# A change to a kernel

A Trainium2 kernel in raw Bass. Each change is traced through the code before it is run; then its result is given, and at the end why.

## The inputs

From the reference program:

~~~python
kernel_name = 'mk_vit_tower_d1_tok_img256_r4_9300f0'
~~~

The reference program's inputs, by name, type and shape:

~~~text
x: float32 [4, 1, 1024, 64]
L0_tok_d_gamma_batched: float32 [1024, 1024]
L0_tok_Wq: float32 [64, 64]
L0_tok_bq: float32 [64]
L0_tok_Wk: float32 [64, 64]
L0_tok_bk: float32 [64]
L0_tok_Wv: float32 [64, 64]
L0_tok_bv: float32 [64]
L0_tok_Wo: float32 [64, 64]
L0_tok_bo: float32 [64]
L0_tok_prelu_a: float32 []
L0_attn_Wx: float32 [64, 128]
L0_attn_bx: float32 [128]
L0_attn_Wbc: float32 [64, 256]
L0_attn_bbc: float32 [256]
L0_attn_Wd: float32 [64, 128]
L0_attn_bd: float32 [128]
L0_attn_Wy: float32 [128, 64]
L0_attn_by: float32 [64]
L0_ffn_gate_w: float32 [64, 16]
L0_ffn_gate_b: float32 [16]
L0_ffn_w1: float32 [16, 64, 128]
L0_ffn_w2: float32 [16, 64, 128]
L0_ffn_w3: float32 [16, 128, 64]
~~~

## The kernel

This version passes the check below. Parts that the changes do not touch are left out, as marked.

~~~python
from contextlib import ExitStack
import concourse.bass as bass
from concourse import mybir
F32 = mybir.dt.float32
F32R = mybir.dt.float32r
BF16 = mybir.dt.bfloat16
I32 = mybir.dt.int32
ALU = mybir.AluOpType
ACT = mybir.ActivationFunctionType
AX_X = mybir.AxisListType.X
PE_ENGINE = mybir.EngineType.PE
P = 128
NB, T, D = 4, 1024, 64
CH = 128
NE, HID = 16, 128
HALVES, UNITS = 2, 4
BH = NB // HALVES
CW = T // 2
JT = T // P
UT = BH * CW // P
HT = 2 * UT
STEPS = JT
BLOCKS = BH * T * 2 // P + NE
GB = 4
GROUPS = BLOCKS // GB
EPS = 1e-5
ZEROINGS = 4
LAST_TILES = 4
COMBINES = HT // LAST_TILES
Q0, K0, X0, B0, C0, D0, G0, V0, WCOLS = 0, 128, 256, 384, 512, 640, 768, 784, 848
BQ, BK, BX, BB, BC, BD, PRELU, BO, NVEC = 0, 1, 2, 3, 4, 5, 6, 7, 8
RY, RG, RV, NROW = 0, 64, 80, 144
VW, VB, VO, VCOLS = 0, 128, 256, 320
K_Y = 1
K_NORM1 = 2
K_TURN1 = 7
K_SSM = 8
K_OUT = 14
K_NORM2 = 14
K_TURN2 = 19
K_GATE = 20
K_CHOOSE = 21
K_COUNT = 22
K_PLACE = 23
K_OWNER = 24
UB = STEPS * BH
MIX_BEATS = UNITS * UB
BEATS = MIX_BEATS + K_OWNER + 1
PROJ_BEAT = 4
HELPED = 2
W12_HIGH_BEATS = [36, 38, MIX_BEATS + 4, MIX_BEATS + 6]
W12_LOW_BEATS = [MIX_BEATS + 1, MIX_BEATS + 2, MIX_BEATS + 8, MIX_BEATS + 9]
SLOT_BUFS = 4
def build_layer(nc, xT, dgT, wproj, vecs, rows, wvo, wy, w12, w3, out):
    with ExitStack() as ctx:
        def sb(name, shape, dt=F32):
            return ctx.enter_context(nc.sbuf_tensor(name, shape, dt))
        def sem(name):
            return ctx.enter_context(nc.semaphore(name))
        slots_dram = [nc.dram_tensor(f"slots{h}", [BLOCKS * P, 2 * D], F32).ap() for h in range(HALVES)]
        results_dram = [nc.dram_tensor(f"results{h}", [BLOCKS * P, D], F32).ap() for h in range(HALVES)]
        x_raw = sb("x_raw", [P, NB * T])
        x_parts = sb("x_parts", [P, BH * T], F32R)
        qk = sb("qk", [P, HALVES, 3, BH * T], F32R)
        dg = sb("dg", [P, 2, JT, CW])
        v = sb("v", [P, HALVES, BH, JT, D])
        mixed = sb("mixed", [P, 2, BH, CW])
        ret = sb("ret", [P, CW])
        h = sb("h", [P, HALVES, HT, D])
        centered = sb("centered", [P, 2, UT, D])
        squares = sb("squares", [P, 2, UT, D])
        normed = squares
        prelu_neg = squares[:, 0]
        stats = sb("stats", [P, 2, 5, UT])
        ssm_rows = sb("ssm_rows", [P, UT, 2 * D])
        ffn_rows = sb("ffn_rows", [P, HALVES, HT, 2 * D])
        ssm_in = sb("ssm_in", [P, BH, CW], F32R)
        gate_in = sb("gate_in", [P, BH, CW], F32R)
        keep = sb("keep", [P, 2, CW])
        take = sb("take", [P, 2, CW])
        xb = sb("xb", [P, 2, CW])
        cb = sb("cb", [P, 2, CW])
        drive = take
        state = sb("state", [P, BH, 2, CW])
        read = cb
        w_raw = mixed[:, :, :, :].rearrange("p a b n -> p (a b n)")[:, 0:WCOLS]
        w_hi = sb("w_hi", [P, WCOLS], F32R)
        w_lo = sb("w_lo", [P, WCOLS], F32R)
        gate_w = sb("gate_w", [P, 2 * NE], F32R)
        vec = sb("vec", [P, NVEC])
        neg_bd = sb("neg_bd", [P, 1])
        eps = sb("eps", [P, 1])
        row = sb("row", [P, NROW])
        wy_sb = sb("wy_sb", [P, D])
        ident = sb("ident", [P, P])
        before = sb("before", [P, P], BF16)
        ones = sb("ones", [P, P], BF16)
        rank_of = sb("rank_of", [P, NE])
        not_first = sb("not_first", [P, NE, HT])
        ones16 = sb("ones16", [P, NE])
        block_no = sb("block_no", [1, BLOCKS])
        iota_i = sb("iota_i", [P, BLOCKS], I32)
        zeros = sb("zeros", [P, 256])
        logits = sb("logits", [P, HT, NE])
        best = sb("best", [P, HALVES, 2, HT])
        top = sb("top", [P, 2, HT, NE])
        r_a, slot = (x_raw[:, k * HT * NE:(k + 1) * HT * NE].rearrange("p (i e) -> p i e", e=NE) for k in range(2))
        counts, counts_to = (x_raw[:, k * HT * NE:(k + 1) * HT * NE].rearrange("p (e i) -> p e i", i=HT)
                             for k in range(2, 4))
        r_b = sb("r_b", [P, HT])
        chosen = sb("chosen", [P, HT, NE], BF16)
        n_int = sb("n_int", [P, NE], I32)
        n_blocks = sb("n_blocks", [P, NE])
        blocks_to = sb("blocks_to", [P, NE])
        first_slot = sb("first_slot", [P, NE])
        offset = counts_to
        slot_f = sb("slot_f", [P, HT, 2])
        slot_i = sb("slot_i", [P, HALVES, HT, 2], I32)
        owner = x_raw[0:1, 4 * HT * NE:4 * HT * NE + BLOCKS * NE].rearrange("p (n e) -> p n e", e=NE)
        owner_f = sb("owner_f", [1, BLOCKS])
        owner_i = sb("owner_i", [1, HALVES, BLOCKS], I32)
        diff = sb("diff", [P, HALVES, HT])
        expd = sb("expd", [P, HALVES, HT])
        den = sb("den", [P, HALVES, HT])
        weight = sb("weight", [P, HALVES, HT, 2])
        place = dg[:, :, :, :].rearrange("p a j t -> p (a j t)")
        wide, narrow = 2 * GB * P, 2 * GB * D
        def over_dg(at, size, c):
            return place[:, at:at + size].rearrange("p (s n c) -> p s n c", s=2, c=c)
        silu = over_dg(0, wide, HID)
        act = over_dg(wide, wide, HID)
        act_t = over_dg(2 * wide, wide, P)
        slots = place[:, 3 * wide:5 * wide].rearrange("p (s n c) -> p s n c", s=SLOT_BUFS, c=2 * D)
        res = over_dg(5 * wide, narrow, D)
        w3_sb = place[:, 5 * wide + narrow:5 * wide + narrow + NE * D]
        slots_t = qk[:, 0, 2, 0:wide].rearrange("p (s n c) -> p s n c", s=2, c=P)
        w12_hi = qk[:, 0, 0:2, :].rearrange("p a n -> p (a n)")
        w12_lo = qk[:, 1, 0:2, :].rearrange("p a n -> p (a n)")
        w12_stage = x_raw[:, BH * T:NB * T].rearrange("p (s n) -> p s n", s=2)
        back_v = x_raw[:, :].rearrange("p (h i k d) -> p h i k d", h=HALVES, k=2, d=D)
        wvo_sb = mixed[0:D, 1, 1, 0:VCOLS]
        bb = ssm_rows[:, :, :].rearrange("p i c -> p (i c)").rearrange("p (s n) -> p s n", s=2)
        ring = ctx.enter_context(nc.psum_tensor("ring", [P, 4, CW], F32))
        acc = ctx.enter_context(nc.psum_tensor("acc", [P, CW], F32))
        bank5 = ctx.enter_context(nc.psum_tensor("bank5", [P, CW], F32))
        bank6 = ctx.enter_context(nc.psum_tensor("bank6", [P, CW], F32))
        bank7 = ctx.enter_context(nc.psum_tensor("bank7", [P, CW], F32))
        ld_w, ld_vec, ld_wo, ld_wy, ld_w3 = (sem(f"ld_{n}") for n in ("w", "vec", "wo", "wy", "w3"))
        ld_w12 = [sem(f"ld_w12_{i}") for i in range(4)]
        ld_x = [sem(f"ld_x{i}") for i in range(NB)]
        ld_dg = [sem(f"ld_dg{i}") for i in range(8)]
        zeroed = sem("zeroed")
        consts_pool = sem("consts_pool")
        consts = sem("consts")
        w_split_hi, w_split = sem("w_split_hi"), sem("w_split")
        x_high, x_split = sem("x_high"), sem("x_split")
        proj_done, proj_high, proj_free = sem("proj_done"), sem("proj_high"), sem("proj_free")
        scores_done, mixed_done, pv_done, ret_done = sem("scores_done"), sem("mixed_done"), sem("pv_done"), sem("ret_done")
        gate_w_done = sem("gate_w_done")
        vo_done, bb_done, b_done = sem("vo_done"), sem("bb_done"), sem("b_done")
        y_done, y_read = sem("y_done"), sem("y_read")
        center = [sem("center1"), sem("center2")]
        squared = [sem("squared1"), sem("squared2")]
        var_done = [sem("var1"), sem("var2")]
        std_done = [sem("std1"), sem("std2")]
        norm_done = [sem("norm1"), sem("norm2")]
        high_done = [sem("high1"), sem("high2")]
        rows_done = [sem("rows1"), sem("rows2")]
        turned = [sem("turned1"), sem("turned2")]
        in_done = [sem("in1"), sem("in2")]
        db_done, xc_done, sig_done, bx_done = sem("db_done"), sem("xc_done"), sem("sig_done"), sem("bx_done")
        xb_done, cb_done = sem("xb_done"), sem("cb_done")
        u_done, scan_done, read_done = sem("u_done"), sem("scan_done"), sem("read_done")
        by_done, wy_done, h2_done = sem("by_done"), sem("wy_done"), sem("h2_done")
        gate_done, logits_done = sem("gate_done"), sem("logits_done")
        chosen_done, count_done, count_read = sem("chosen_done"), sem("count_done"), sem("count_read")
        slot_done, owner_done, diff_done, exp_done = sem("slot_done"), sem("owner_done"), sem("diff_done"), sem("exp_done")
        w12_hi_done, w12_lo_done = sem("w12_hi_done"), sem("w12_lo_done")
        scattered = [sem(f"scattered{i}") for i in range(HALVES)]
        ld_slots = [sem(f"ld_slots{i}") for i in range(SLOT_BUFS)]
        sturned, sin_done = sem("sturned"), sem("sin_done")
        hid_done, silu_done, act_done = sem("hid_done"), sem("silu_done"), sem("act_done")
        aturned, ain_done = sem("aturned"), sem("ain_done")
        res_done, res_read = sem("res_done"), sem("res_read")
        stored = [sem("stored0"), sem("stored1")]
        gathered = [sem(f"gathered{i}") for i in range(HALVES * COMBINES)]
# ... lines 187 to 190 left out
        def unit_of(u):
            return u // 2, u % 2
        def load_of_dg(th, j):
            return ld_dg[4 * th + j // 2]
        def proj_bank(hh, use):
            return ring[:, use % 4, :] if hh == 0 else (bank5, bank6, bank7)[use % 3][:, :]
        def unit_h(u):
            hh, c = unit_of(u)
            return h[:, hh, c * UT:(c + 1) * UT, :]
        def rows_of(which, u):
            hh, c = unit_of(u)
            return ssm_rows[:, :, :] if which == 0 else ffn_rows[:, hh, c * UT:(c + 1) * UT, :]
        def row_of(c0, n, shape):
            return row[:, c0:c0 + n].unsqueeze(1).broadcast_to(shape)
        def add_by(eng, u):
            eng.wait_ge(center[0], u + 1)
            if u >= 1:
                eng.wait_ge(by_done, u)
            eng.tensor_tensor(unit_h(u), unit_h(u), row_of(RY, D, [P, UT, D]), ALU.add).then_inc(by_done, 1)
        def norm_low(eng, which, u):
            eng.wait_ge(high_done[which], u + 1)
            if u >= 1:
                eng.wait_ge(rows_done[which], u)
            eng.tensor_tensor(rows_of(which, u)[:, :, D:2 * D], normed[:, which], rows_of(which, u)[:, :, 0:D],
                              ALU.subtract).then_inc(rows_done[which], 1)
        def ssm_bx(eng, u, b):
            w = 2 * u + b
            eng.wait_ge(bb_done, w + 1)
            eng.wait_ge(xb_done, w + 1)
            if w >= 1:
                eng.wait_ge(bx_done, w)
            eng.tensor_tensor(xb[:, w % 2, :], bb[:, b, :], xb[:, w % 2, :], ALU.mult).then_inc(bx_done, 1)
        def ssm_read(eng, u, b):
            w = 2 * u + b
            eng.wait_ge(scan_done, w + 1)
            eng.wait_ge(cb_done, w + 1)
            if w >= 1:
                eng.wait_ge(read_done, w)
            eng.tensor_tensor(read[:, b, :], state[:, b, u % 2, :], cb[:, w % 2, :], ALU.mult).then_inc(read_done, 1)
        @block.sync
        def _(sp):
            sp.dma_start(w_raw[:, 0:V0], wproj).then_inc(ld_w, 16)
            sp.dma_start(wvo_sb, wvo).then_inc(ld_wo, 16)
            def load_x(b):
                for r in (0, D):
                    sp.dma_start(x_raw[r:r + D, b * T:(b + 1) * T], xT[b]).then_inc(ld_x[b], 16)
# ... lines 237 to 255 left out
            for i in range(4):
                if i >= 2:
                    sp.wait_ge(w12_lo_done, i - 1)
                for r in (0, D):
                    sp.dma_start(w12_stage[r:r + D, i % 2, :], w12[:, i * 1024:(i + 1) * 1024]).then_inc(ld_w12[i], 16)
            sp.wait_ge(mixed_done, MIX_BEATS)
            sp.dma_start(w3_sb[:, :], w3).then_inc(ld_w3, 16)
            def load_slots(hh, g):
                n = hh * GROUPS + g
                if g == 0:
                    sp.wait_ge(scattered[hh], 16 * 2 * HT)
                if n >= SLOT_BUFS:
                    sp.wait_ge(sturned, n - SLOT_BUFS + 1)
                sp.dma_start(slots[:, n % SLOT_BUFS, :, :],
                             slots_dram[hh][g * GB * P:(g + 1) * GB * P, :]
                             .rearrange("(n p) c -> p n c", p=P)).then_inc(ld_slots[n % SLOT_BUFS], 16)
            def store_results(hh, g):
                n = hh * GROUPS + g
                sp.wait_ge(res_read, n + 1)
                sp.dma_start(results_dram[hh][g * GB * P:(g + 1) * GB * P, :]
                             .rearrange("(n p) c -> p n c", p=P), res[:, n % 2, :, :]).then_inc(stored[n % 2], 16)
            for hh in range(HALVES):
                for g in range(GROUPS + SLOT_BUFS):
                    if g < GROUPS:
                        load_slots(hh, g)
                    if g >= SLOT_BUFS:
                        store_results(hh, g - SLOT_BUFS)
            for hh in range(HALVES):
                for m in range(COMBINES):
                    sp.wait_ge(combined, hh * COMBINES + m + 1)
                    for bb in range(BH):
                        t0 = m * LAST_TILES // BH
                        nt = LAST_TILES // BH
                        sp.dma_start(
                            out[hh * BH + bb, t0 * P:(t0 + nt) * P, :].rearrange("(t p) d -> p t d", p=P),
                            h[:, hh, :, :].rearrange("p (t b) d -> p t b d", b=BH)[:, t0:t0 + nt, bb, :]
                        ).then_inc(out_done, 16)
            sp.wait_ge(out_done, 16 * HALVES * COMBINES * BH)
        @block.gpsimd
        def _(pool):
            n = [0]
            def link(ins):
                n[0] += 1
                ins.then_inc(consts_pool, 1)
                pool.wait_ge(consts_pool, n[0])
            link(pool.memset(zeros[:, :], 0.0))
            link(pool.memset(ident[:, :], 0.0))
            link(pool.affine_select(out=ident[:, :], in_=ident[:, :], compare_op=ALU.not_equal, fill=1.0,
                                    base=0, pattern=[[-1, P]], channel_multiplier=1))
            link(pool.memset(ones[:, :], 1.0))
            link(pool.affine_select(out=before[:, :], in_=ones[:, :], compare_op=ALU.is_gt, fill=0.0,
                                    base=0, pattern=[[1, P]], channel_multiplier=-1))
            link(pool.memset(eps[:, :], EPS))
            link(pool.memset(ones16[:, :], 1.0))
            link(pool.memset(not_first[:, :, :], 1.0))
            link(pool.memset(not_first[:, :, 0:1], 0.0))
            link(pool.iota(iota_i[:, 0:NE], [[-1, NE]], NE, 0))
            link(pool.tensor_copy(rank_of[:, :], iota_i[:, 0:NE]))
            link(pool.iota(iota_i[:, :], [[1, BLOCKS]], 0, 0))
            pool.tensor_copy(block_no[:, :], iota_i[0:1, :]).then_inc(consts, 1)
            for b in range(BH, NB):
                pool.wait_ge(x_high, b + 1)
                pool.wait_ge(x_split, b)
                c = slice(b % BH * T, (b % BH + 1) * T)
                pool.tensor_tensor(x_parts[D:P, c], x_raw[D:P, b * T:(b + 1) * T], x_parts[D:P, c],
                                   ALU.subtract).then_inc(x_split, 1)
            for m in range(BEATS):
                for u in range(HELPED):
                    k = m - (u + 1) * UB
                    if k == K_NORM1 + 2:
                        add_by(pool, u)
                    if k == K_NORM1 + 3:
                        norm_low(pool, 0, u)
                    if k in (K_SSM + 1, K_SSM + 3):
                        ssm_bx(pool, u, (k - K_SSM) // 2)
                    if k in (K_SSM + 2, K_SSM + 4):
                        ssm_read(pool, u, (k - K_SSM) // 2 - 1)
                    if k == K_NORM2 + 3:
                        norm_low(pool, 1, u)
            def scatter(hh):
                pool.wait_ge(zeroed, 16 * HALVES * ZEROINGS)
                pool.wait_ge(rows_done[1], 2 * hh + 2)
                pool.wait_ge(slot_done, hh + 1)
                for i in range(HT):
                    for k in range(2):
                        pool.indirect_dma_start(
                            out=slots_dram[hh], out_offset=bass.IndirectOffsetOnAxis(ap=slot_i[:, hh, i, k:k + 1], axis=0),
                            in_=ffn_rows[:, hh, i, :], in_offset=None).then_inc(scattered[hh], 16)
            def gather(hh):
                n0 = hh * GROUPS
                for s in range(2):
                    pool.wait_ge(stored[s], 16 * ((n0 + GROUPS) // 2))
                if hh == 0:
                    pool.wait_ge(w12_lo_done, 4)
                    pool.wait_ge(owner_done, HALVES)
                for m in range(COMBINES):
                    for i in range(m * LAST_TILES, (m + 1) * LAST_TILES):
                        for k in range(2):
                            pool.indirect_dma_start(
                                out=back_v[:, hh, i, k, :], out_offset=None, in_=results_dram[hh],
                                in_offset=bass.IndirectOffsetOnAxis(ap=slot_i[:, hh, i, k:k + 1], axis=0)
                            ).then_inc(gathered[hh * COMBINES + m], 16)
            scatter(0)
            scatter(1)
            gather(0)
            gather(1)
        @block.scalar
        def _(s):
            def projections(hh, uses):
                for use in uses:
                    b, kind, th = (use - 2) // 4, (use - 2) % 4 // 2, use % 2
                    s.wait_ge(proj_done, 10 * hh + use + 1)
                    dst = qk[:, hh, 1 if kind == 0 else 0, b * T + th * CW:b * T + (th + 1) * CW]
                    s.activation(dst, proj_bank(hh, use), ACT.Identity,
                                 bias=vec[:, (BK if kind == 0 else BQ):(BK if kind == 0 else BQ) + 1]).then_inc(proj_high, 1)
            def norm_squares(which, u):
                s.wait_ge(center[which], u + 1)
                if u >= 1:
                    s.wait_ge(rows_done[which], u)
                s.activation(squares[:, which], centered[:, which], ACT.Square).then_inc(squared[which], 1)
            def norm_std(which, u):
                s.wait_ge(var_done[which], u + 1)
                s.activation(stats[:, which, 3, :], stats[:, which, 2, :], ACT.Sqrt, scale=1.0 / D,
                             bias=eps[:, 0:1]).then_inc(std_done[which], 1)
            def norm_high(which, u):
                s.wait_ge(norm_done[which], u + 1)
                if which == 0 and u >= 1:
                    s.wait_ge(turned[0], 2 * u)
                    s.wait_ge(bx_done, 2 * u)
                s.activation(rows_of(which, u)[:, :, 0:D].bitcast(F32R), normed[:, which], ACT.Copy).then_inc(high_done[which], 1)
            def take_turned(which, u):
                dst = ssm_in if which == 0 else gate_in
                for b in range(BH):
                    s.wait_ge(turned[which], 2 * u + b + 1)
                    if u >= 1:
                        if which == 0:
                            s.wait_ge(xc_done, 2 * u)
                        else:
                            s.wait_ge(gate_done, u)
                    s.activation(dst[:, b, :], (bank6, bank7)[b][:, :], ACT.Copy).then_inc(in_done[which], 1)
            def sigmoids(u, b):
                w = 2 * u + b
                s.wait_ge(db_done, w + 1)
                if w >= 2:
                    s.wait_ge(scan_done, w - 1)
                s.activation(take[:, w % 2, :], bank6[:, :], ACT.Sigmoid, bias=vec[:, BD:BD + 1]).then_inc(sig_done, 1)
                s.activation(keep[:, w % 2, :], bank6[:, :], ACT.Sigmoid, scale=-1.0, bias=neg_bd[:, 0:1]).then_inc(sig_done, 1)
                s.wait_ge(b_done, w + 1)
                s.wait_ge(turned[0], 2 * u + 2)
                s.activation(bb[:, b, :], bank7[:, :], ACT.Identity, bias=vec[:, BB:BB + 1]).then_inc(bb_done, 1)
            def x_and_c(u, b):
                w = 2 * u + b
                s.wait_ge(xc_done, w + 1)
                if w >= 2:
                    s.wait_ge(u_done, w - 1)
                    s.wait_ge(wy_done, u)
                s.activation(xb[:, w % 2, :], bank7[:, :], ACT.Identity, bias=vec[:, BX:BX + 1]).then_inc(xb_done, 1)
                s.activation(cb[:, w % 2, :], bank6[:, :], ACT.Identity, bias=vec[:, BC:BC + 1]).then_inc(cb_done, 1)
# ... lines 414 to 418 left out
            s.wait_ge(vo_done, 1)
            s.activation(w_hi[:, V0:V0 + D], acc[:, 0:D], ACT.Copy).then_inc(w_split_hi, 1)
            def x_highs(hh):
                for b in range(hh * BH, (hh + 1) * BH):
                    s.wait_ge(ld_x[b], 32)
                    if b == BH:
                        s.wait_ge(proj_done, 10)
                    c = b % BH * T
                    s.activation(x_parts[:, c:c + T], x_raw[:, b * T:(b + 1) * T], ACT.Copy).then_inc(x_high, 1)
            x_highs(0)
            s.wait_ge(ld_vec, 32)
            projections(0, range(2, 10))
            s.wait_ge(consts, 1)
            x_highs(1)
            def take_y(u):
                s.wait_ge(pv_done, (u + 1) * STEPS)
                if u >= 1:
                    s.wait_ge(y_done, u)
                s.activation(ret[:, :], acc[:, :], ACT.Identity, bias=vec[:, BO:BO + 1]).then_inc(ret_done, 1)
            def w12_high(i):
                s.wait_ge(ld_w12[i], 32)
                s.wait_ge(scores_done, 2 * UB)
                c = slice(i * 1024, (i + 1) * 1024)
                s.activation(w12_hi[:, c], w12_stage[:, i % 2, :], ACT.Copy).then_inc(w12_hi_done, 1)
            for m in range(BEATS):
                if m - PROJ_BEAT in range(2, 10):
                    projections(1, [m - PROJ_BEAT])
                for u in range(UNITS):
                    k = m - (u + 1) * UB
                    if k == K_Y:
                        take_y(u)
                    for which, k0 in enumerate((K_NORM1, K_NORM2)):
                        if k == k0 + 1:
                            norm_squares(which, u)
                        if k == k0 + 2:
                            norm_std(which, u)
                        if k == k0 + 3:
                            norm_high(which, u)
                    if k == K_TURN1:
                        take_turned(0, u)
                    if k == K_TURN2:
                        take_turned(1, u)
                    if k in (K_SSM, K_SSM + 2):
                        sigmoids(u, (k - K_SSM) // 2)
                    if k in (K_SSM + 1, K_SSM + 3):
                        x_and_c(u, (k - K_SSM) // 2)
                    if k == K_PLACE and u % 2 == 1:
                        hh = u // 2
                        s.wait_ge(diff_done, hh + 1)
                        s.activation(expd[:, hh, :], diff[:, hh, :], ACT.Exp).then_inc(exp_done, 1)
                if m in W12_HIGH_BEATS:
                    w12_high(W12_HIGH_BEATS.index(m))
            def take_slots(n):
                s.wait_ge(sturned, n + 1)
                if n >= 2:
                    s.wait_ge(hid_done, n - 1)
                s.activation(slots_t[:, n % 2].rearrange("p n c -> p (n c)"), ring[:, 0, :], ACT.Copy).then_inc(sin_done, 1)
            def silus(n):
                s.wait_ge(hid_done, n + 1)
                if n >= 2:
                    s.wait_ge(act_done, n - 1)
                h1 = ring[:, 1:3, :].rearrange("p a (n c) -> p (a n) c", c=2 * HID)[:, :, 0:HID]
                s.activation(silu[:, n % 2], h1, ACT.Silu).then_inc(silu_done, 1)
            def take_act(n):
                s.wait_ge(aturned, n + 1)
                if n >= 2:
                    s.wait_ge(res_done, n - 1)
                s.activation(act_t[:, n % 2].rearrange("p n c -> p (n c)"), ring[:, 3, :], ACT.Copy).then_inc(ain_done, 1)
            for hh in range(HALVES):
                for g in range(GROUPS + 2):
# ... lines 489 to 495 left out
        def _(pe):
            def split_product(dst, moving, lo_col, n, last=True):
                pe.matmul(dst, w_hi[:, lo_col:lo_col + n], moving, start=True, stop=False)
                return pe.matmul(dst, w_lo[:, lo_col:lo_col + n], moving, start=False, stop=True)
            def projections(hh, uses):
                for use in uses:
                    banks = 3 if hh else 4
                    if use >= banks:
                        pe.wait_ge(proj_free, 10 * hh + use - banks + 1)
                    if use < 2:
                        b = use
                        pe.wait_ge(x_split, hh * BH + b + 1)
                        for j in range(JT):
                            x0 = b * T + j * P
                            for part, w in enumerate((w_hi, w_lo)):
                                mm = pe.matmul(proj_bank(hh, use)[:, j * D:(j + 1) * D], x_parts[:, x0:x0 + P],
                                               w[:, V0:V0 + D], start=part == 0, stop=part == 1)
                    else:
                        b, kind, th = (use - 2) // 4, (use - 2) % 4 // 2, use % 2
                        x0 = b * T + th * CW
                        mm = split_product(proj_bank(hh, use), x_parts[:, x0:x0 + CW], K0 if kind == 0 else Q0, P)
                    mm.then_inc(proj_done, 1)
            def scores(m):
                u, j, b = m // UB, m % UB // BH, m % BH
                hh, th = unit_of(u)
                if m % UB == 0:
                    pe.wait_ge(proj_free, 10 * hh + 10)
                if m >= 4:
                    pe.wait_ge(mixed_done, m - 3)
                for part in range(2):
                    mm = pe.matmul(ring[:, m % 4, :], qk[:, hh, 1 + part, b * T + j * P:b * T + (j + 1) * P],
                                   qk[:, hh, 0, b * T + th * CW:b * T + (th + 1) * CW],
                                   start=part == 0, stop=part == 1)
                mm.then_inc(scores_done, 1)
            def pv(step):
                u, j = step // STEPS, step % STEPS
                pe.wait_ge(mixed_done, BH * (step + 1))
                if j == 0 and u >= 1:
                    pe.wait_ge(ret_done, u)
                for b in range(BH):
                    mm = pe.matmul(acc[b * D:(b + 1) * D, :], v[:, u // 2, b, j, :], mixed[:, step % 2, b, :],
                                   start=j == 0, stop=j == JT - 1)
                mm.then_inc(pv_done, 1)
            def turn_y(u):
                pe.wait_ge(ret_done, u + 1)
                if u == 0:
                    pe.wait_ge(proj_free, 20)
                else:
                    pe.wait_ge(h2_done, u)
                for t in range(UT // BH):
                    mm = pe.transpose(bank5[:, t * P:(t + 1) * P], ret[:, t * P:(t + 1) * P], ident[:, :])
                mm.then_inc(y_done, 1)
            def turn_rows(which, u):
# ... lines 549 to 553 left out
                elif u == 0:
                    pe.wait_ge(proj_free, 20)
                else:
                    pe.wait_ge(in_done[1], 2 * u)
                    pe.wait_ge(logits_done, u)
# ... lines 559 to 562 left out
            def delta_and_b(u, b):
                w = 2 * u + b
                pe.wait_ge(in_done[0], 2 * u + 2)
                if b == 1:
                    pe.wait_ge(cb_done, w)
                    pe.wait_ge(xb_done, w)
                split_product(bank6[:, :], ssm_in[:, b, :], D0, CH).then_inc(db_done, 1)
                split_product(bank7[:, :], ssm_in[:, b, :], B0, CH).then_inc(b_done, 1)
            def x_and_c(u, b):
                w = 2 * u + b
                pe.wait_ge(sig_done, 2 * w + 2)
                split_product(bank6[:, :], ssm_in[:, b, :], C0, CH)
                pe.wait_ge(bb_done, w + 1)
                split_product(bank7[:, :], ssm_in[:, b, :], X0, CH).then_inc(xc_done, 1)
            def ssm_out(u):
                if u == 0:
                    pe.wait_ge(ld_wy, 16)
                pe.wait_ge(y_read, u + 1)
                if u == 2:
                    pe.wait_ge(count_read, 1)
                pe.wait_ge(read_done, 2 * u + 2)
                for i in range(UT):
                    b, t = i % BH, i // BH
                    mm = pe.matmul(bank5[:, i * D:(i + 1) * D], read[:, b, t * P:(t + 1) * P], wy_sb[:, :],
                                   start=True, stop=True)
                mm.then_inc(wy_done, 1)
            def gate(u):
                pe.wait_ge(gate_w_done, 1)
                pe.wait_ge(in_done[1], 2 * u + 2)
                for i in range(UT):
                    b, t = i % BH, i // BH
                    mm = pe.matmul(bank6[:, i * 2 * NE:(i + 1) * 2 * NE], gate_in[:, b, t * P:(t + 1) * P],
                                   gate_w[:, :], start=True, stop=True)
                mm.then_inc(gate_done, 1)
            def count(hh):
                pe.wait_ge(chosen_done, hh + 1)
                if hh == 0:
                    pe.wait_ge(y_read, 3)
                else:
                    pe.wait_ge(h2_done, UNITS)
                picked = chosen[:, :, :].rearrange("p i e -> p (i e)")
                pe.matmul(bank5[:, 0:HT * NE], before[:, :], picked, start=True, stop=True)
                pe.matmul(bank5[:, HT * NE:2 * HT * NE], ones[:, :], picked, start=True, stop=True).then_inc(count_done, 1)
            pe.wait_ge(ld_wo, 16)
            pe.matmul(acc[:, 0:D], wvo_sb[:, VW:VW + P], wvo_sb[:, VO:VO + D], start=True, stop=True)
            pe.matmul(acc[:, D:2 * D], wvo_sb[:, VB:VB + P], wvo_sb[:, VO:VO + D], start=True, stop=True).then_inc(vo_done, 1)
            pe.wait_ge(w_split, 2)
            projections(0, range(10))
            pe.wait_ge(consts, 1)
            scores(0)
            for m in range(BEATS):
                if m + 1 < MIX_BEATS:
                    scores(m + 1)
                if m % BH == 1 and BH < m <= MIX_BEATS + 1:
                    pv(m // BH - 1)
                if m - PROJ_BEAT in range(10):
                    projections(1, [m - PROJ_BEAT])
                for u in range(UNITS):
                    k = m - (u + 1) * UB
                    if k == K_Y + 1:
                        turn_y(u)
                    if k == K_TURN1:
                        turn_rows(0, u)
                    if k in (K_SSM, K_SSM + 2):
                        delta_and_b(u, (k - K_SSM) // 2)
                    if k in (K_SSM + 1, K_SSM + 3):
                        x_and_c(u, (k - K_SSM) // 2)
                    if k == K_OUT:
                        ssm_out(u)
                    if k == K_TURN2:
                        turn_rows(1, u)
                    if k == K_GATE:
                        gate(u)
                    if k == K_COUNT and u % 2 == 1:
                        count(u // 2)
            experts = {}
            def turn_slots(hh, g):
                n = hh * GROUPS + g
                pe.wait_ge(ld_slots[n % SLOT_BUFS], 16 * (n // SLOT_BUFS + 1))
                if n >= 1:
                    pe.wait_ge(sin_done, n)
                for k in range(GB):
                    mm = pe.transpose(ring[:, 0, k * P:(k + 1) * P], slots[:, n % SLOT_BUFS, k, :], ident[:, :])
                mm.then_inc(sturned, 1)
            def hidden(hh, g):
# ... lines 648 to 652 left out
                _, experts[n] = nc.values_load_multi_w_load_instructions(
                    owner_i[0:1, hh, g * GB:(g + 1) * GB], engines=[PE_ENGINE], min_val=0, max_val=NE - 1,
                    skip_runtime_bounds_check_because="the owner of a block is at most NE - 1")
                pe.wait_ge(sin_done, n + 1)
                if n >= 1:
                    pe.wait_ge(act_done, n)
                for k in range(GB):
                    for part, w in enumerate((w12_hi, w12_lo)):
                        mm = pe.matmul(ring[:, 1 + k // 2, k % 2 * 2 * HID:(k % 2 + 1) * 2 * HID], slots_t[:, n % 2, k, :],
                                       w[:, bass.ds(experts[n][k] * (2 * HID), 2 * HID)], start=part == 0, stop=part == 1)
                mm.then_inc(hid_done, 1)
            def turn_act(n):
                pe.wait_ge(act_done, n + 1)
                if n >= 1:
                    pe.wait_ge(ain_done, n)
                for k in range(GB):
                    mm = pe.transpose(ring[:, 3, k * P:(k + 1) * P], act[:, n % 2, k, :], ident[:, :])
                mm.then_inc(aturned, 1)
            def result(n):
                if n == 0:
                    pe.wait_ge(ld_w3, 16)
                    pe.wait_ge(ret_done, UNITS)
                else:
                    pe.wait_ge(res_read, n)
                pe.wait_ge(ain_done, n + 1)
                for k in range(GB):
                    mm = pe.matmul(acc[:, k * D:(k + 1) * D], act_t[:, n % 2, k, :],
                                   w3_sb[:, bass.ds(experts[n][k] * D, D)], start=True, stop=True)
                mm.then_inc(res_done, 1)
            pe.wait_ge(mixed_done, MIX_BEATS)
            for hh in range(HALVES):
                for g in range(GROUPS + 3):
# ... lines 685 to 693 left out
        def _(dve):
            steps = [0]
            def link(ins):
                steps[0] += 1
                ins.then_inc(dve_step, 1)
                dve.wait_ge(dve_step, steps[0])
            def x_lows():
                for b in range(BH):
                    dve.wait_ge(x_high, b + 1)
                    c = slice(b % BH * T, (b % BH + 1) * T)
                    dve.tensor_tensor(x_parts[D:P, c], x_raw[D:P, b * T:(b + 1) * T], x_parts[D:P, c],
                                      ALU.subtract).then_inc(x_split, 1)
            def projections(hh, uses):
                for use in uses:
                    if use < 2:
                        dve.wait_ge(proj_done, 10 * hh + use + 1)
                        dve.tensor_tensor(v[:, hh, use], proj_bank(hh, use).rearrange("p (j d) -> p j d", d=D),
                                          row_of(RV, D, [P, JT, D]), ALU.add).then_inc(proj_free, 1)
                        continue
                    b, kind, th = (use - 2) // 4, (use - 2) % 4 // 2, use % 2
                    c = slice(b * T + th * CW, b * T + (th + 1) * CW)
                    dve.wait_ge(proj_high, 8 * hh + use - 1)
                    r = slice(0, P) if kind == 0 else slice(D, P)
                    dve.scalar_tensor_tensor(out=qk[r, hh, 2 if kind == 0 else 0, c], in0=proj_bank(hh, use)[r, :],
                                             scalar=vec[r, (BK if kind == 0 else BQ):(BK if kind == 0 else BQ) + 1],
                                             in1=qk[r, hh, 1 if kind == 0 else 0, c], op0=ALU.add, op1=ALU.subtract
                                             ).then_inc(proj_free, 1)
            def mix_beat(m):
                u, j, b = m // UB, m % UB // BH, m % BH
                if u < 2 and j % 2 == 0 and b == 0:
                    dve.wait_ge(load_of_dg(u, j), 16)
                dve.wait_ge(scores_done, m + 1)
                if m >= 2 * BH:
                    dve.wait_ge(pv_done, m // BH - 1)
                dve.tensor_tensor(mixed[:, m // BH % 2, b, :], ring[:, m % 4, :], dg[:, u % 2, j, :],
                                  ALU.mult).then_inc(mixed_done, 1)
            def prelu(u):
                dve.wait_ge(y_done, u + 1)
                if u >= 1:
                    dve.wait_ge(rows_done[0], u)
                y = bank5[:, :].rearrange("p (i d) -> p i d", d=D)
                link(dve.tensor_scalar(prelu_neg, y, 0.0, vec[:, PRELU:PRELU + 1], ALU.min, ALU.mult))
                dve.scalar_tensor_tensor(out=unit_h(u), in0=y, scalar=0.0, in1=prelu_neg, op0=ALU.max,
                                         op1=ALU.add).then_inc(y_read, 1)
            def norm_center(which, u):
                hu = unit_h(u)
                dve.wait_ge((y_read, h2_done)[which], u + 1)
                link(dve.tensor_reduce(stats[:, which, 0, :], hu, AX_X, ALU.add))
                link(dve.tensor_scalar(stats[:, which, 1, :], stats[:, which, 0, :], -1.0 / D, None, ALU.mult))
                dve.tensor_tensor(centered[:, which], hu, stats[:, which, 1, :].unsqueeze(2).broadcast_to([P, UT, D]),
                                  ALU.add).then_inc(center[which], 1)
            def norm_var(which, u):
                dve.wait_ge(squared[which], u + 1)
                dve.tensor_reduce(stats[:, which, 2, :], squares[:, which], AX_X, ALU.add).then_inc(var_done[which], 1)
            def norm_scale(which, u):
                dve.wait_ge(std_done[which], u + 1)
                link(dve.reciprocal(stats[:, which, 4, :], stats[:, which, 3, :]))
                if u >= 1:
                    dve.wait_ge(high_done[which], u)
                dve.tensor_tensor(normed[:, which], centered[:, which],
                                  stats[:, which, 4, :].unsqueeze(2).broadcast_to([P, UT, D]), ALU.mult).then_inc(norm_done[which], 1)
            def ssm_scan(u, b):
                w = 2 * u + b
                dve.wait_ge(bx_done, w + 1)
                dve.wait_ge(sig_done, 2 * w + 2)
                dve.tensor_tensor(drive[:, w % 2, :], take[:, w % 2, :], xb[:, w % 2, :], ALU.mult).then_inc(u_done, 1)
                dve.wait_ge(u_done, w + 1)
                if u >= 2:
                    dve.wait_ge(read_done, w - 3)
                start = 0.0 if u % 2 == 0 else state[:, b, 0, CW - 1:CW]
                dve.tensor_tensor_scan(state[:, b, u % 2, :], keep[:, w % 2, :], drive[:, w % 2, :], start,
                                       ALU.mult, ALU.add).then_inc(scan_done, 1)
            def residual(u):
                hu = unit_h(u)
                dve.wait_ge(wy_done, u + 1)
                dve.wait_ge(by_done, u + 1)
                dve.tensor_tensor(hu, bank5[:, :].rearrange("p (i d) -> p i d", d=D), hu, ALU.add).then_inc(h2_done, 1)
            def w12_low(i):
                dve.wait_ge(scores_done, MIX_BEATS)
                dve.wait_ge(w12_hi_done, i + 1)
                c = slice(i * 1024, (i + 1) * 1024)
                dve.tensor_tensor(w12_lo[:, c], w12_stage[:, i % 2, :], w12_hi[:, c], ALU.subtract).then_inc(w12_lo_done, 1)
            def take_logits(u):
                hh, c = unit_of(u)
                dve.wait_ge(gate_done, u + 1)
                parts = bank6[:, 0:2 * UT * NE].rearrange("p (i a e) -> p i a e", a=2, e=NE)
                lg = logits[:, c * UT:(c + 1) * UT, :]
                link(dve.tensor_tensor(lg, parts[:, :, 0, :], row_of(RG, NE, [P, UT, NE]), ALU.add))
                dve.tensor_tensor(lg, parts[:, :, 1, :], lg, ALU.add).then_inc(logits_done, 1)
# ... lines 783 to 799 left out
                in_tile = bank5[:, HT * NE:2 * HT * NE].rearrange("p (i e) -> p e i", e=NE)
                link(dve.tensor_copy(counts[:, :, :], in_tile))
                link(dve.tensor_tensor_scan(counts_to[:, :, :].rearrange("p e i -> p (e i)"),
                                            not_first[:, :, :].rearrange("p e i -> p (e i)"),
                                            counts[:, :, :].rearrange("p e i -> p (e i)"), 0.0, ALU.mult, ALU.add))
                link(dve.tensor_scalar(n_int[:, :], counts_to[:, :, HT - 1], float(P - 1), None, ALU.add))
                link(dve.tensor_scalar(n_int[:, :], n_int[:, :], 7, None, ALU.logical_shift_right))
                link(dve.tensor_copy(n_blocks[:, :], n_int[:, :]))
                link(dve.tensor_tensor_scan(blocks_to[:, :], ones16[:, :], n_blocks[:, :], 0.0, ALU.mult, ALU.add))
                link(dve.tensor_tensor(first_slot[:, :], blocks_to[:, :], n_blocks[:, :], ALU.subtract))
                link(dve.tensor_tensor(offset[:, :, :], counts_to[:, :, :], counts[:, :, :], ALU.subtract))
                link(dve.scalar_tensor_tensor(out=offset[:, :, :], in0=first_slot[:, :].unsqueeze(2).broadcast_to([P, NE, HT]),
                                              scalar=float(P), in1=offset[:, :, :], op0=ALU.mult, op1=ALU.add))
                dve.tensor_tensor(slot[:, :, :], bank5[:, 0:HT * NE].rearrange("p (i e) -> p i e", e=NE),
                                  offset[:, :, :].rearrange("p e i -> p i e"), ALU.add).then_inc(count_read, 1)
                dve.wait_ge(count_read, hh + 1)
                for k in range(2):
                    link(dve.tensor_tensor(r_a[:, :, :], slot[:, :, :], top[:, k], ALU.mult))
                    link(dve.tensor_reduce(slot_f[:, :, k], r_a[:, :, :], AX_X, ALU.add))
                dve.tensor_copy(slot_i[:, hh], slot_f[:, :, :]).then_inc(slot_done, 1)
            def owners(hh):
                link(dve.tensor_tensor(owner[:, :, :], blocks_to[0:1, :].unsqueeze(1).broadcast_to([1, BLOCKS, NE]),
                                       block_no[:, :].unsqueeze(2).broadcast_to([1, BLOCKS, NE]), ALU.is_le))
                link(dve.tensor_reduce(owner_f[:, :], owner[:, :, :], AX_X, ALU.add))
                link(dve.tensor_scalar(owner_f[:, :], owner_f[:, :], float(NE - 1), None, ALU.min))
                dve.tensor_copy(owner_i[:, hh, :], owner_f[:, :]).then_inc(owner_done, 1)
            def weights(hh):
                dve.wait_ge(exp_done, hh + 1)
                link(dve.tensor_scalar(den[:, hh, :], expd[:, hh, :], 1.0, None, ALU.add))
                link(dve.reciprocal(weight[:, hh, :, 0], den[:, hh, :]))
                link(dve.tensor_tensor(weight[:, hh, :, 1], expd[:, hh, :], weight[:, hh, :, 0], ALU.mult))
            dve.wait_ge(w_split_hi, 1)
            dve.tensor_tensor(w_lo[:, 0:V0], w_raw[:, 0:V0], w_hi[:, 0:V0], ALU.subtract).then_inc(w_split, 1)
            dve.wait_ge(w_split_hi, 2)
            dve.tensor_tensor(w_lo[:, V0:V0 + D], acc[:, 0:D], w_hi[:, V0:V0 + D], ALU.subtract).then_inc(w_split, 1)
            link(dve.tensor_copy(row[:, RV:RV + D], acc[:, D:2 * D]))
            x_lows()
            dve.wait_ge(ld_vec, 32)
            link(dve.tensor_scalar(neg_bd[:, :], vec[:, BD:BD + 1], -1.0, None, ALU.mult))
            projections(0, range(10))
            dve.wait_ge(consts, 1)
            for m in range(BEATS):
                if m < MIX_BEATS:
                    mix_beat(m)
                if m - PROJ_BEAT in range(2):
                    projections(1, [m - PROJ_BEAT])
                if m - PROJ_BEAT - 1 in range(2, 10):
                    projections(1, [m - PROJ_BEAT - 1])
                for u in range(UNITS):
                    k = m - (u + 1) * UB
                    for which, k0 in enumerate((K_NORM1, K_NORM2)):
                        if k == k0:
                            (residual if which else prelu)(u)
                        if k == k0 + 1:
                            norm_center(which, u)
                        if k == k0 + 2:
                            norm_var(which, u)
                        if k == k0 + 3:
                            norm_scale(which, u)
                        if k == k0 + 4 and u >= HELPED:
                            norm_low(dve, which, u)
                    if k == K_NORM1 + 2 and u >= HELPED:
                        add_by(dve, u)
                    if k in (K_SSM + 2, K_SSM + 4):
                        b = (k - K_SSM) // 2 - 1
                        if u >= HELPED:
                            ssm_bx(dve, u, b)
                        ssm_scan(u, b)
                        if u >= HELPED:
                            ssm_read(dve, u, b)
                    if k == K_GATE:
                        take_logits(u)
                    if k == K_CHOOSE and u % 2 == 1:
                        choose(u // 2)
                    if k == K_PLACE and u % 2 == 1:
                        place_tokens(u // 2)
                    if k == K_OWNER and u % 2 == 1:
                        owners(u // 2)
                if m in W12_LOW_BEATS:
                    w12_low(W12_LOW_BEATS.index(m))
            weights(0)
            weights(1)
            def gated(n):
                dve.wait_ge(silu_done, n + 1)
                if n >= 2:
                    dve.wait_ge(aturned, n - 1)
                h2 = ring[:, 1:3, :].rearrange("p a (n c) -> p (a n) c", c=2 * HID)[:, :, HID:2 * HID]
                dve.tensor_tensor(act[:, n % 2], h2, silu[:, n % 2], ALU.mult).then_inc(act_done, 1)
            def take_result(n):
                dve.wait_ge(res_done, n + 1)
                if n >= 2:
                    dve.wait_ge(stored[n % 2], 16 * (n // 2))
                dve.tensor_copy(res[:, n % 2], acc[:, 0:GB * D].rearrange("p (n d) -> p n d", d=D)).then_inc(res_read, 1)
            for hh in range(HALVES):
                for g in range(1, GROUPS + 3):
                    if g <= GROUPS:
                        gated(hh * GROUPS + g - 1)
                    if g >= 3:
                        take_result(hh * GROUPS + g - 3)
            for hh in range(HALVES):
# ... lines 900 to 906 left out
def kernel(**inputs):
# ... lines 908 to 910 left out
    def a(name):
        return np.asarray(inputs[name])
    def both(m):
        return np.concatenate([m, m], axis=0)
# ... lines 915 to 934 left out
    args = [nc.dram_tensor(k, m.shape, mybir.dt.from_np(m.dtype), kind="ExternalInput").ap() for k, m in arrays.items()]
    out = nc.dram_tensor("out", (NB, T, D), F32, kind="ExternalOutput").ap()
# ... lines 937 to 940 left out
~~~

## The check

Each version is built for the chip and then run in the instruction-level simulator with its race detector on. The run must end, and the outputs must be finite and agree with the reference within bounds. A version can fail by a data race, a semaphore race, a deadlock, NaN or inf, wrong values, a read of memory that it has not written, or a refusal by the build. The simulator fills memory that was never written with NaN and refuses most reads of bytes that still belong to an earlier tile. The race detector takes semaphore waits and drains, with what follows from them, as order. Queue order serves between TensorE's matmuls and transposes, except in the row-tile case below; on another engine it does not order a compute instruction's write after an earlier compute instruction's read, whatever the distance. It also counts as data races, when nothing orders them, two engines on one PSUM bank and 32-partition quadrant, reads included; two matmuls from different row tiles of one tiling mode into one bank and quadrant; and two Pool instructions in which different Q7 cores both read or both write the same 16 partitions, the cores being counted from each operand's start partition. A wait on an engine's compute instruction covers its earlier compute instructions. Most reads of SBUF or PSUM bytes last written under another tensor's name are refused, padding included.

## Change 1, to the kernel above

~~~diff
--- before.py
+++ after.py
@@ -33,16 +33,17 @@
 VW, VB, VO, VCOLS = 0, 128, 256, 320
 K_Y = 1
 K_NORM1 = 2
-K_TURN1 = 7
-K_SSM = 8
-K_OUT = 14
-K_NORM2 = 14
-K_TURN2 = 19
-K_GATE = 20
-K_CHOOSE = 21
-K_COUNT = 22
-K_PLACE = 23
-K_OWNER = 24
+K_TURN1 = 8
+K_SSM = 9
+K_OUT = 16
+K_NORM2 = 16
+K_TURN2 = 22
+K_GATE = 23
+K_CHOOSE = 24
+K_COUNT = 25
+K_PLACE = 26
+K_OWNER = 27
+LEAD = 2
 UB = STEPS * BH
 MIX_BEATS = UNITS * UB
 BEATS = MIX_BEATS + K_OWNER + 1
@@ -51,6 +52,7 @@
 W12_HIGH_BEATS = [36, 38, MIX_BEATS + 4, MIX_BEATS + 6]
 W12_LOW_BEATS = [MIX_BEATS + 1, MIX_BEATS + 2, MIX_BEATS + 8, MIX_BEATS + 9]
 SLOT_BUFS = 4
+WARM = 60
 def build_layer(nc, xT, dgT, wproj, vecs, rows, wvo, wy, w12, w3, out):
     with ExitStack() as ctx:
         def sb(name, shape, dt=F32):
@@ -90,6 +92,7 @@
         vec = sb("vec", [P, NVEC])
         neg_bd = sb("neg_bd", [P, 1])
         eps = sb("eps", [P, 1])
+        spare = sb("spare", [P, 3 * UNITS])
         row = sb("row", [P, NROW])
         wy_sb = sb("wy_sb", [P, D])
         ident = sb("ident", [P, P])
@@ -298,11 +301,11 @@
                 n[0] += 1
                 ins.then_inc(consts_pool, 1)
                 pool.wait_ge(consts_pool, n[0])
+            link(pool.memset(ones[:, :], 1.0))
             link(pool.memset(zeros[:, :], 0.0))
             link(pool.memset(ident[:, :], 0.0))
             link(pool.affine_select(out=ident[:, :], in_=ident[:, :], compare_op=ALU.not_equal, fill=1.0,
                                     base=0, pattern=[[-1, P]], channel_multiplier=1))
-            link(pool.memset(ones[:, :], 1.0))
             link(pool.affine_select(out=before[:, :], in_=ones[:, :], compare_op=ALU.is_gt, fill=0.0,
                                     base=0, pattern=[[1, P]], channel_multiplier=-1))
             link(pool.memset(eps[:, :], EPS))
@@ -328,8 +331,8 @@
                         norm_low(pool, 0, u)
                     if k in (K_SSM + 1, K_SSM + 3):
                         ssm_bx(pool, u, (k - K_SSM) // 2)
-                    if k in (K_SSM + 2, K_SSM + 4):
-                        ssm_read(pool, u, (k - K_SSM) // 2 - 1)
+                    if k == K_SSM + 3:
+                        ssm_read(pool, u, 0)
                     if k == K_NORM2 + 3:
                         norm_low(pool, 1, u)
             def scatter(hh):
@@ -447,6 +450,11 @@
                     k = m - (u + 1) * UB
                     if k == K_Y:
                         take_y(u)
+                    if k == K_TURN1 - 2:
+                        s.activation(spare[:, 3 * u:3 * u + 1], eps[:, :], ACT.Sigmoid)
+                    if k in (0, K_NORM2):
+                        at = 3 * u + (1 if k == 0 else 2)
+                        s.activation(spare[:, at:at + 1], eps[:, :], ACT.Sqrt)
                     for which, k0 in enumerate((K_NORM1, K_NORM2)):
                         if k == k0 + 1:
                             norm_squares(which, u)
@@ -603,16 +611,20 @@
                 picked = chosen[:, :, :].rearrange("p i e -> p (i e)")
                 pe.matmul(bank5[:, 0:HT * NE], before[:, :], picked, start=True, stop=True)
                 pe.matmul(bank5[:, HT * NE:2 * HT * NE], ones[:, :], picked, start=True, stop=True).then_inc(count_done, 1)
+            pe.wait_ge(consts_pool, 1)
+            for i in range(WARM):
+                pe.matmul(ring[:, 0, 0:P], ones[:, :], ones[:, :], start=True, stop=True)
             pe.wait_ge(ld_wo, 16)
             pe.matmul(acc[:, 0:D], wvo_sb[:, VW:VW + P], wvo_sb[:, VO:VO + D], start=True, stop=True)
             pe.matmul(acc[:, D:2 * D], wvo_sb[:, VB:VB + P], wvo_sb[:, VO:VO + D], start=True, stop=True).then_inc(vo_done, 1)
             pe.wait_ge(w_split, 2)
             projections(0, range(10))
             pe.wait_ge(consts, 1)
-            scores(0)
+            for m in range(LEAD):
+                scores(m)
             for m in range(BEATS):
-                if m + 1 < MIX_BEATS:
-                    scores(m + 1)
+                if m + LEAD < MIX_BEATS:
+                    scores(m + LEAD)
                 if m % BH == 1 and BH < m <= MIX_BEATS + 1:
                     pv(m // BH - 1)
                 if m - PROJ_BEAT in range(10):
@@ -865,7 +877,7 @@
                         if u >= HELPED:
                             ssm_bx(dve, u, b)
                         ssm_scan(u, b)
-                        if u >= HELPED:
+                        if u >= HELPED or b == BH - 1:
                             ssm_read(dve, u, b)
                     if k == K_GATE:
                         take_logits(u)
~~~

### Trace

**Step 1. The hunks.**
- Constants: K_TURN1 8, K_SSM 9, K_OUT and K_NORM2 16, K_TURN2 22, K_GATE to K_OWNER 23 to 27. BEATS becomes 64 + 28 = 92. LEAD = 2, WARM = 60.
- `spare`, [P, 12] fp32, is a new SBUF tensor.
- Pool prologue: the memset of `ones` becomes the first `link`.
- Pool loop: it keeps `ssm_read(u, 0)` only, at K_SSM + 3, after `ssm_bx(u, 1)`.
- ScalarE loop: three activations per unit from `eps` into `spare`, with no semaphore.
- PE prologue: a wait on `consts_pool` 1 and 60 matmuls into ring bank 0.
- PE: `scores` runs two beats ahead.
- DVE: it also does `ssm_read(u, 1)` for u = 0, 1.

**Step 2. Space.** The large tensors, in bytes per partition: x_raw 16384, x_parts 8192, qk 49152, dg 32768, v 8192, mixed 8192, ret 2048, h 8192, centered and squares 8192, stats 320, ssm_rows 4096, ffn_rows 16384, ssm_in and gate_in 8192, keep to cb 16384, state 8192, w_hi and w_lo 6784. That is 201664. The small ones add about 10344, giving 212008. `spare` adds 48, giving 212056. The Trainium skill's SBUF page puts usable space at about 208 KiB. Some 800 bytes remain, and padding of the 4-byte tensors takes under 100. It fits.

**Step 3. Warm-up matmuls.** Are the operands written? `link(pool.memset(ones[:, :], 1.0))` makes the first increment of `consts_pool`, and Pool waits after each one, so `pe.wait_ge(consts_pool, 1)` can be met only by that memset first. bf16 operands into 128 fp32 columns of one bank are legal. `before` reads `ones` later, which is a read beside reads. Ring bank 0 is next written by `projections(0)` use 0, also on PE with full row tiles, and its first matmul in each column range has `start`. DVE reads the bank after `proj_done` 1. Closed.

**Step 4. `spare`.** Is `eps` written before ScalarE reads it? `s.wait_ge(consts, 1)` stands before the beat loop, and `consts` comes from Pool's last constant instruction, after the linked memset of `eps`. Columns 3u, 3u+1, 3u+2 run from 0 to 11, each written once and never read. Both functions are ordinary ACTIVATEs; their values at 1e-5 are finite. No ordering is needed.

**Step 5. LEAD = 2.** UB is 16. The prologue issues scores 0 and 1; score 0 waits `proj_free` 10, which frees all the ring banks of half 0. Beats 0 and 1 issue scores 2 and 3 into banks 2 and 3. Beat 2 issues score 4 into bank 0 after `mixed_done` 1, so mix_beat(0) has read that bank. At beat 30, score 32 waits `proj_free` 20 and `mixed_done` 29; DVE reaches projection use 9 of half 1 at beat 14. Beat 61 issues score 63.

Could the longer lead close a cycle with `pv`? At beat 17, score 19 waits `mixed_done` 16, hence mix_beat(15), which waits `pv_done` 6. That is step 5, issued at PE beat 13. Then pv(7) waits `mixed_done` 16. In general beat m needs DVE only through mix_beat(m-2), whose own needs are in earlier PE beats. No cycle.

**Step 6. The split `ssm_read`.** For u = 0, Pool's read w = 0 waits `scan_done` 1, `cb_done` 1 and increments `read_done` to 1. DVE's w = 1 waits `scan_done` 2, `cb_done` 2, `read_done` 1 and makes 2. For u = 1, Pool waits 2 and makes 3; DVE waits 3 and makes 4. For u = 2, DVE waits 4. The increments are one chain, so no semaphore race follows.

`read = cb`, and w % 2 equals b, so each read is elementwise in place. `ssm_out` waits `read_done` 2u + 2, covering both engines through the chain. ScalarE rewrites `cb` after `wy_done` u. A scan for u = 2, b = 1 (w = 5) waits `read_done` 2, which covers DVE's read of the same state buffer. The DVE read after scan is closed by `eng.wait_ge(scan_done, w + 1)`, not by queue order.

**Step 7. Pool's new order.** Can `ssm_bx(u, 1)` block while `ssm_read(u, 0)` is needed? It needs `xb_done` 2u + 2, from ScalarE, which needs PE's x_and_c, sigmoids(u, 1), and `scan_done` 2u from the previous unit; its other waits are `u_done` 2u and `wy_done` u, also the previous unit. None needs read(u, 0). DVE's scan(u, 1) needs `bx_done` 2u + 2, and then DVE's read needs Pool's read. The chain runs one way.

**Step 8. Bank 5 under the new beats.** Unit 0's ssm_out and residual fall at beat 32; turn_y(1) at 34 waits `h2_done` 1. Turn_y(2) and prelu(2) fall at 50, choose(0) at 56, count(0) at 57, place_tokens(0) at 58, and ssm_out(2) at 64 with `count_read` 1. Turn_y(3) is at 66 after residual(2) at 64. Count(1) is at 89, after residual(3) at 80. PE order keeps each wait reachable.

**Step 9. Banks 6 and 7.** For unit u, delta and x_and_c take k = 9 to 12, turn_rows(1, u) 22, gate 23. The next unit's turn_rows(0) is at u's 24 and waits `in_done[1]` 2u' and `logits_done` u', where u' is that next unit. Take_logits is on DVE at 23, so it is reachable. Part of turn_rows is left out; its printed waits agree with this order.

**Step 10. Overlapping stages on ScalarE, DVE and Pool.** Unit u at k coincides with unit u+1 at k - 16. At 18/2, DVE runs norm_var(1, u) and then prelu(u+1), whose `y_done` needs only ret from beat 17/1. At 19/3, norm_scale(1, u) precedes norm_center(0, u+1), while ScalarE runs norm_high(1, u) and then norm_squares(0, u+1); the two norms use different halves of `squares`, `centered` and `stats`. At 25/9, count precedes delta. At 26/10, Exp precedes x_and_c on ScalarE, while place_tokens needs only PE's beat 25. Choose is partly left out, so its internal order is not judged. On Pool, norm_low(1, 0) at 35 precedes add_by(1) at 36, with the needed increments in beats no later.

`ssm_rows` is rewritten at k = 5, after `turned[0]` and `bx_done` 2u, both reached by the previous unit's k = 13.

**Step 11. Ends and aliases.** The last beat is 91, where k for u = 3 is 27, so owners(1) still runs. W12 low pieces start at 65, and `scores_done` 64 is reachable from beat 61. Its stage is x_raw columns from 2048; slot scratch ends at 1792. The overlays of dg still wait `mixed_done` 64.

**Step 12. Weighing.** No step leaves a fault. The riskiest new access is DVE's in-place `ssm_read(u, 1)` beside Pool's `ssm_read(u, 0)`; `eng.wait_ge(read_done, w)` together with the `scan_done` and `cb_done` waits closes it. The residual doubt lies in the left-out lines and the narrow SBUF margin. The forecast is a pass.

Verdict before the run: it passes the check (chance of passing: 93 in 100).

### Result

The version passed the check.

## Why change 1 passed

A near version failed with a data race:

~~~text
RaceCondition: Single-core race (core 0)
WRITE(before) without proper synchronization with prior op READ(before) which is PE instruction #29, but this WRITE is only synchronized with PE instructions through #0.
Prior Instruction I-1208 :  PE Matmult out=[dt.float32@ring_set:[[2048, 128], [1, 128]]] in=[dt.bfloat16@before_set:[[128, 128], [1, 128]], dt.bfloat16@before_set:[[128, 128], [1, 128]]] start_tensor_calc=True stop_tensor_calc=True tile_size=(128, 128) tile_position=(0, 0) 
[cut]
~~~

From that version to this one (the hunks that bear on the fault; 2 others are left out):

~~~diff
--- before.py
+++ after.py
@@ -156,5 +156,4 @@
         consts_pool = sem("consts_pool")
         consts = sem("consts")
-        warm_in = sem("warm_in")
         w_split_hi, w_split = sem("w_split_hi"), sem("w_split")
         x_high, x_split = sem("x_high"), sem("x_split")
@@ -303,9 +302,9 @@
                 ins.then_inc(consts_pool, 1)
                 pool.wait_ge(consts_pool, n[0])
+            link(pool.memset(ones[:, :], 1.0))
             link(pool.memset(zeros[:, :], 0.0))
             link(pool.memset(ident[:, :], 0.0))
             link(pool.affine_select(out=ident[:, :], in_=ident[:, :], compare_op=ALU.not_equal, fill=1.0,
                                     base=0, pattern=[[-1, P]], channel_multiplier=1))
-            link(pool.memset(ones[:, :], 1.0))
             link(pool.affine_select(out=before[:, :], in_=ones[:, :], compare_op=ALU.is_gt, fill=0.0,
                                     base=0, pattern=[[1, P]], channel_multiplier=-1))
@@ -612,7 +612,7 @@
                 pe.matmul(bank5[:, 0:HT * NE], before[:, :], picked, start=True, stop=True)
                 pe.matmul(bank5[:, HT * NE:2 * HT * NE], ones[:, :], picked, start=True, stop=True).then_inc(count_done, 1)
-            pe.wait_ge(warm_in, 1)
+            pe.wait_ge(consts_pool, 1)
             for i in range(WARM):
-                pe.matmul(ring[:, 0, 0:P], before[:, :], before[:, :], start=True, stop=True)
+                pe.matmul(ring[:, 0, 0:P], ones[:, :], ones[:, :], start=True, stop=True)
             pe.wait_ge(ld_wo, 16)
             pe.matmul(acc[:, 0:D], wvo_sb[:, VW:VW + P], wvo_sb[:, VO:VO + D], start=True, stop=True)
@@ -841,5 +841,4 @@
                 link(dve.reciprocal(weight[:, hh, :, 0], den[:, hh, :]))
                 link(dve.tensor_tensor(weight[:, hh, :, 1], expd[:, hh, :], weight[:, hh, :, 0], ALU.mult))
-            dve.memset(before[:, :], 0.0).then_inc(warm_in, 1)
             dve.wait_ge(w_split_hi, 1)
             dve.tensor_tensor(w_lo[:, 0:V0], w_raw[:, 0:V0], w_hi[:, 0:V0], ALU.subtract).then_inc(w_split, 1)
~~~

The warm-up matmuls are the risky place. They run on PE in the prologue while Pool is still building constants. Their operand must be written before them and must not be rewritten after them without a wait for those reads.

`link(pool.memset(ones[:, :], 1.0))` is now Pool's first instruction. Pool waits on each increment before the next, so `pe.wait_ge(consts_pool, 1)` covers exactly that memset. No printed line writes `ones` again; the `affine_select` into `before` only reads it.

The near version read `before` instead, after `dve.memset(before[:, :], 0.0).then_inc(warm_in, 1)`. Pool's `affine_select` with `out=before[:, :]` overwrites the same tensor and waits on nothing from PE. The message says the write to `before` has no synchronization with the read by PE instruction #29, and that it is synchronized with PE only through #0. The writer is likely that `affine_select`, since the message as cut does not name it. The deciding rule comes from the check's text and the message: a write needs a wait that covers earlier reads on another engine.

`spare` has one column per activation, which avoids repeated writes to one address. No run shown here tests a single shared column.

The split `ssm_read` is held by the `read_done`, `scan_done` and `cb_done` waits.

On a chip. No chip run of this version is shown, and a pass in the simulator leaves that open.

The trace in hindsight. The forecast was right. Step 3 decided it: it found the first-increment order of `ones` and that `before` only reads it. Step 12 ranked the split `ssm_read` as riskiest, whereas the near version broke in the warm-up operand; both were closed.

Step 10 has one false phrase, "whose `y_done` needs only ret": `turn_y(u+1)` also waits `pe.wait_ge(h2_done, u)` with its own u, that is `h2_done` u + 1. The previous unit's residual at k = 16 meets it, as step 8 has it, so the conclusion stands. Step 5's "In general beat m needs DVE only through mix_beat(m-2)" holds for `pv` and, its `proj_free` wait apart, for `scores`: `projections`, `turn_y`, `turn_rows`, `ssm_out` and `count` wait on other DVE work, such as `proj_free`, `h2_done`, `logits_done`, `y_read` and `chosen_done`, all of it from earlier beats, so no cycle follows.

The SBUF sum recounts to 212056 of about 208 KiB. Steps 9 and 10 rested partly on left-out lines of `turn_rows`, `choose` and `place_tokens`; the pass settles those doubts and the space doubt for this check.

To carry over. When warm-up matmuls are added in a prologue, check that their operand is written before the wait that releases them and that no other engine writes it again without waiting for those reads.
